# A change to a kernel

A Trainium2 kernel in raw Bass. Each change is traced through the code before it is run; then its result is given, and at the end why.

## The inputs

From the reference program:

~~~python
kernel_name = 'mk_metaformer_d1_conv_nchw2048_r4_c02cf1'
_drawn_inputs = setup_inputs
def setup_inputs(seed: int=0):
    np.random.seed(seed)
    _w = jnp.asarray
    def _rec_inputs():
        import jax
        import jax.numpy as jnp
        _gk = jax.random.key(seed)
        x = -0.0002221 + 1 * jax.random.normal(jax.random.fold_in(_gk, 1), (16, 512, 24, 8), jnp.float32)
        return x
    x = _rec_inputs()
    def _L0_conv_setup():
        import jax, jax.numpy as jnp
        from jax import lax
        import numpy as np
        B, C, H, W = (16, 512, 24, 8)
        CR = C // 8
        key = jax.random.key(seed)
        k1, k2, k3, k4 = jax.random.split(key, 4)
        x = jax.random.normal(k1, (B, C, H, W), dtype=jnp.float32)
        fc1_w = jax.random.normal(k2, (CR, C), dtype=jnp.float32) * (1.0 / np.sqrt(C))
        fc2_w = jax.random.normal(k3, (C, CR), dtype=jnp.float32) * (1.0 / np.sqrt(CR))
        sa_w = jax.random.normal(k4, (1, 2, 7, 7), dtype=jnp.float32) * 0.1
        return {'x': x, 'fc1_w': fc1_w, 'fc2_w': fc2_w, 'sa_w': sa_w}
    _L0_conv_all = _L0_conv_setup()
    _L0_conv_in = {k: v for k, v in _L0_conv_all.items() if k in ('fc1_w', 'fc2_w', 'sa_w')}
    del _L0_conv_all
    def _L0_ffn_setup():
        import jax, jax.numpy as jnp
        import numpy as np
        EPS = 1e-05
        def _bitlinear(x, w):
            rms = jax.lax.rsqrt(jnp.maximum(jnp.mean(w * w), EPS))
            w_quant = jnp.clip(jnp.round(w * rms), -1.0, 1.0) / rms
            w_quant = jax.lax.stop_gradient(w_quant - w) + w
            scale = 127.0 / jnp.maximum(jnp.max(jnp.abs(x), axis=-1, keepdims=True), EPS)
            x_quant = jnp.clip(jnp.round(x * scale), -128.0, 127.0) / scale
            x_quant = jax.lax.stop_gradient(x_quant - x) + x
            return jnp.einsum('bsd,fd->bsf', x_quant, w_quant)
        key = jax.random.key(seed)
        k1, k2, k3 = jax.random.split(key, 3)
        n_embd, d_ff = (512, 2048)
        B, S = (4, 512)
        x = jax.random.normal(k1, (B, S, n_embd), dtype=jnp.float32)
        w1 = jax.random.normal(k2, (d_ff, n_embd), dtype=jnp.float32) * 0.02
        w2 = jax.random.normal(k3, (n_embd, d_ff), dtype=jnp.float32) * 0.02
        return {'x': x, 'w1': w1, 'w2': w2}
    _L0_ffn_all = _L0_ffn_setup()
    _L0_ffn_in = {k: v for k, v in _L0_ffn_all.items() if k in ('w1', 'w2')}
    del _L0_ffn_all
    return {'x': x, 'L0_conv_fc1_w': _L0_conv_in['fc1_w'], 'L0_conv_fc2_w': _L0_conv_in['fc2_w'], 'L0_conv_sa_w': _L0_conv_in['sa_w'], 'L0_ffn_w1': _L0_ffn_in['w1'], 'L0_ffn_w2': _L0_ffn_in['w2']}
def setup_inputs(seed=0):
    import zlib
    import numpy as np
    out = dict(_drawn_inputs(seed))
    spreads = {}
    factors = {}
    for name, (base, spread) in spreads.items():
        noise = np.random.default_rng([zlib.crc32(name.encode()), seed]).standard_normal(out[name].shape)
        drawn = base * np.exp(spread * noise) if base else spread * noise
        out[name] = jnp.asarray(drawn.astype(out[name].dtype))
    for name, factor in factors.items():
        out[name] = (out[name] * factor).astype(out[name].dtype)
    return out
~~~

## The kernel

This version passes the check below. Parts that the changes do not touch are left out, as marked.

~~~python
import concourse.bass as bass
# ... lines 2 to 8 stand in the diff
    J = fc1_w.shape[0]
    KS = sa_w.shape[2]
    HALO = KS // 2
    P = 128
    IMG = H * W
    TOK = 2 * IMG
    NT = TOK // P
    NC = C // P
    NF = F // P
    FB = F // 512
    NP = B // 2
# ... lines 20 to 23 left out
    F16_ZERO = 1536.0
    MAGIC = 1.5 * 2 ** 23 + 0x6600
# ... lines 26 to 28 left out
    with ctx:
# ... lines 30 to 33 left out
        def sem(name):
            return ctx.enter_context(nc.semaphore(name))
        w1_room = sb("w1_room", [P, NF * C])
        w1_raw = w1_room[:, :].rearrange("p (k c) -> p k c", c=C)
        w2_raw = sb("w2_raw", [P, NC, F])
        w1T = sb("w1T", [P, NC, F], f16)
        w2T = sb("w2T", [P, NF, C], f16)
# ... lines 41 to 52 left out
        id16 = sb("id16", [P, P], f16)
# ... lines 54 to 66 left out
        v1 = sb("v1", [P, NT, C])
        pv = [sb(f"pv{i}", [P, NT, C]) for i in range(2)]
        t = [sb(f"t{i}", [P, NT, C]) for i in range(2)]
# ... lines 70 to 75 stand in the diff
                  for i in range(2)]
        junk = sb("junk", [P, F], bf16)
        junk_v = sb("junk_v", [P, F], bf16)
# ... lines 79 to 112 left out
        q2 = [sb(f"q2_{i}", [P, 1]) for i in range(2)]
        s2 = [sb(f"s2_{i}", [P, 1]) for i in range(2)]
        ps_h = [pb(f"ps_h{i}", [P, 512]) for i in range(2)]
        ps_t = [pb(f"ps_t{i}", [P, 1024], f16) for i in range(2)]
        ps_o = pb("ps_o", [P, 512])
        front = [pb(f"front{i}", [P, 512]) for i in range(2)]
# ... lines 119 to 125 stand in the diff
        ms_ps = ps_o[:, 4 * P - 2:4 * P]
        ROW_COLS = 3 * 2 * W
        BAND_ROWS = ROWS + 2 * HALO
        PER_BANK = 512 // ROW_COLS
        band_ps = [(0, PER_BANK, ps_h[0][:, 0:PER_BANK * ROW_COLS]),
                   (PER_BANK, PER_BANK, ps_h[1][:, 0:PER_BANK * ROW_COLS]),
# ... lines 132 to 158 left out
        w_turned = sem("w_turned")
# ... lines 160 to 165 left out
        xt_ready = sem("xt_ready")
# ... lines 167 to 189 left out
        xq_turned = sem("xq_turned")
        xq_ready = sem("xq_ready")
        h_done = sem("h_done")
# ... lines 193 to 199 stand in the diff
        res_turned = sem("res_turned")
        out_ready = sem("out_ready")
        block = ctx.enter_context(nc.Block())
        class Pair:
            def __init__(self, c):
                self.c, self.par = c, c % 2
            def at(self, k, more=0):
                return k * self.c + more
            def half(self, k, more=0):
                return k * (self.c // 2) + more
            def plus(self, d):
                return Pair(self.c + d)
        class Tile:
            def __init__(self, pair, s):
                self.pair, self.s = pair.plus(s // NT), s % NT
# ... lines 215 to 220 stand in the diff
        def copied(k, n):
            for semaphore, banks in ((w_copied_v, BY_VECTOR), (w_copied_s, BY_SCALAR)):
                if n in banks[k]:
                    return semaphore, k * len(banks[0]) + banks[k].index(n) + 1
        def wait(eng, semaphore, value):
            if value > 0:
                eng.wait_ge(semaphore, value)
        def weight_block(k, n, m):
            return (m // 2, 2 * n + m % 2) if k == 0 else (n // 2, n % 2 * 8 + m)
        def weight_dst(k, n):
            if k == 0:
                return w1T[:, :, 2 * n * P:(2 * n + 2) * P]
            return w2T[:, n % 2 * 8:(n % 2 + 1) * 8, tile_cols(n // 2)]
        def weight_src(k, n):
            return ps_t[n % 2][:, :].rearrange("p (a b) -> p a b", b=2 * P if k == 0 else P)
# ... lines 236 to 241 left out
        def low_halves(ap):
            return ap.bitcast(f16).rearrange("p (c two) -> p c two", two=2)[:, :, 0]
        def tile_cols(s):
            return slice(s * P, (s + 1) * P)
        @block.sync
        def _(sp):
            def load_x(pair, source=None):
                wait(sp, x_turned, pair.at(NT, -NT))
                for i in range(2):
                    src = x_v[pair.at(2, i) if source is None else source * 2 + i]
                    sp.dma_start(x_in[pair.par][:, :, i * IMG:(i + 1) * IMG], src).then_inc(x_loaded[pair.par], 16)
            def store_out(pair):
                for i in range(2):
                    wait(sp, out_ready, pair.at(NT, 2 + i))
                    sp.dma_start(out_v[pair.at(2, i)], out_sb[pair.par][:, :, i * IMG:(i + 1) * IMG]).then_inc(out_stored[pair.par], 16)
            for par in range(2):
                sp.sem_inc(out_stored[par], 32)
            sp.wait_ge(taps_zeroed, 1)
            for wi in range(W):
                first = max(0, wi + HALO - (W - 1))
                last = min(KS - 1, wi + HALO)
                slot = (W - 1) - (wi + HALO - first)
                sp.dma_start(taps_rev[wi:TAPS:W, :, slot:slot + last - first + 1],
                             sa_w[0, :, :, first:last + 1].rearrange("c d k -> d c k")).then_inc(taps_loaded, 16)
            w1_v = w1.rearrange("(k p) c -> p k c", p=P)
            w2_v = w2.rearrange("(k p) f -> p k f", p=P)
            for i in range(4):
                sp.dma_start(w1_raw[:, 4 * i:4 * i + 4, :], w1_v[:, 4 * i:4 * i + 4, :]).then_inc(w1_loaded[i], 16)
            load_x(Pair(1))
# ... lines 271 to 285 stand in the diff
        def _(pool):
            made = [0]
            def step(ins):
# ... lines 289 to 291 left out
            for m in (id32, id16, idb):
# ... lines 293 to 297 left out
            for m in (id32, id16, idb):
# ... lines 299 to 312 left out
            def round_weights(k, raw):
                pool.wait_ge(w_rms_ready, k + 1)
                for i in (1, 3):
                    part = quarter(k, raw, i)
                    pool.tensor_scalar(part, part, w_rms[:, k:k + 1], MAGIC, ALU.mult, ALU.add).then_inc(w_odd_rounded, 1)
# ... lines 318 to 327 left out
            def rstd(out_ap, tmp, var, eps, n, signal):
                chain.link(pool.tensor_scalar(tmp, var, eps, 1.0, ALU.add, ALU.mult))
                pool.tensor_tensor(out_ap, tmp, half_pow[:, 0:n], ALU.pow).then_inc(signal, 1)
            def normalise1(pair, *tiles):
                cols = slice(tiles[0], tiles[-1] + 1)
                wait(pool, stats1_ready, pair.at(NT, tiles[-1] + 1))
                chain.link(pool.tensor_scalar(ve1[:, cols], mv1[:, cols, 1], LN_EPS1, 1.0, ALU.add, ALU.mult))
                chain.mark(pool.tensor_tensor(rs1[:, cols], ve1[:, cols], half_pow[:, cols], ALU.pow))
                chain.link(pool.tensor_scalar(minus_mean[:, cols], mv1[:, cols, 0], -1.0, 0.0, ALU.mult, ALU.add))
                wait(pool, v1_turned, pair.at(NC))
                wait(pool, scaled, pair.at(NT))
                for s in tiles:
                    pool.tensor_scalar(v1[:, s, :], xt[pair.par][:, s, :], minus_mean[:, s:s + 1], rs1[:, s:s + 1],
                                       ALU.add, ALU.mult).then_inc(normed, 1)
# ... lines 342 to 344 left out
                rstd(rs2[tile.par][:, :], ve2[:, :], mv2[tile.par][:, 1:2], LN_EPS2, 1, rs2_ready)
            def round_x(tile):
                wait(pool, q1_ready, tile.at(1, 1))
# ... lines 348 to 356 stand in the diff
            normalise1(Pair(1), 0, 1, 2)
            rstd2(Tile(Pair(0), 0))
            round_x(Tile(Pair(0), 0))
            weight_rms(1)
            round_weights(1, w2_raw)
            rstd2(Tile(Pair(0), 1))
            round_x(Tile(Pair(0), 1))
            round_g(Tile(Pair(0), 0))
            rstd2(Tile(Pair(0), 2))
            round_x(Tile(Pair(0), 2))
            round_g(Tile(Pair(0), 1))
            normalise1(Pair(2), 0, 1, 2)
            def body(pair, attend, normalise):
                for s in range(NT):
                    if normalise:
                        rstd2(Tile(pair.plus(1), s))
                        round_x(Tile(pair.plus(1), s))
                    if attend and s == NT - 1:
                        normalise1(pair.plus(3), 0)
                    if normalise or s < NT - 2:
                        round_g(Tile(pair, s + 2))
                if attend:
                    normalise1(pair.plus(3), 1, 2)
            for c in range(6):
                body(Pair(c), True, True)
            body(Pair(6), False, True)
            body(Pair(7), False, False)
        @block.scalar
        def _(act):
            for i in range(2):
                act.dma_start(x_in[0][:, :, i * IMG:(i + 1) * IMG], x_v[i]).then_inc(x_loaded[0], 16)
            act.dma_start(fc1_raw[:, :], fc1_w).then_inc(fc_loaded, 16)
            act.dma_start(fc2_raw[:, :, :], fc2_w.rearrange("(k p) j -> p k j", p=P)).then_inc(fc_loaded, 16)
            def copy(out_ap, in_ap, signal, func=ACT.Copy, **more):
                act.activation(out_ap, in_ap, func, **more).then_inc(signal, 1)
            def copy_x(tile, bank):
                wait(act, x_turned, tile.at(1, 1))
                wait(act, q1_ready, tile.at(1, 1 - 2 * NT))
                copy(xt[tile.pair.par][:, tile.s, :], front[bank][:, :], xt_ready)
            def token_mean(pair, k, bank):
# ... lines 397 to 399 left out
                for i in range(2):
                    wait(act, mean_ready, pair.at(2 * NC, 2 * k + i - 1))
                    copy(junk_m[:, i, :], front[bank][:, i * IMG:(i + 1) * IMG], mean_ready, scale=1.0 / IMG,
                         accum_out=pooled[:, k, 2 + i:3 + i])
            def gate_channels(pair):
                wait(act, fc2_done, pair.at(1, 1))
                wait(act, ca_ready, pair.at(1))
                copy(ca_tanh[:, :, :], fc2_ps, ca_tanh_ready, ACT.Tanh, scale=0.5)
            def copy_caT(pair):
                wait(act, ca_turned, pair.at(1, 1))
                wait(act, ca_spread, pair.at(NT))
                copy(caT[:, :], caT_ps[0:6, :], caT_ready)
            def sum_channels(tile):
# ... lines 413 to 415 left out
                copy(junk_p[:, :], pv[tile.pair.par][:, tile.s, :], summed, scale=1.0 / C,
                     accum_out=ch_stat[tile.pair.par][:, tile.s, 0:1])
            def gate_tokens(pair):
                wait(act, conv_sum_ready, pair.at(1, 1))
                copy(sg_tanh[pair.par][:, :], conv_sum[:, :], sg_tanh_ready, ACT.Tanh, scale=0.5)
            def copy_xq(tile, bank):
                wait(act, xq_turned, tile.at(1, 1))
                wait(act, h_done, tile.at(FB, FB - NT * FB))
                copy(xq[tile.pair.par][:, tile.s, :, :],
# ... lines 425 to 431 stand in the diff
                    wait(act, h_done, tile.at(FB, b + 1))
# ... lines 433 to 444 stand in the diff
                wait(act, out_stored[tile.pair.par], tile.pair.half(32, 32))
                copy(out_sb[tile.pair.par][:, :, tile_cols(tile.s)],
                     front[bank][:, :].rearrange("p (k q) -> p k q", k=NC), out_ready)
            def squares(k, raw, loaded, turns):
                for turn in turns:
                    i = [i for i in range(4) if i not in SQUARES_BY_VECTOR[k]][turn]
                    act.wait_ge(loaded[i], 16)
                    wait(act, squares_done, 3 * k + turn)
                    dst = junk[:, :].rearrange("p (a b) -> p a b", b=C) if k == 0 else junk[:, :]
                    copy(dst, quarter(k, raw, i), squares_done, ACT.Square, accum_out=w_sq[:, k, i:i + 1])
            def copy_weights(k, banks):
                for n in banks:
                    act.wait_ge(w_turned, 8 * k + n + 1)
                    copy(weight_dst(k, n), weight_src(k, n), w_copied_s, ACT.Tanh, scale=16.0,
                         bias=sharp_bias[:, 0:1])
            pair0, pair1, pair2 = Pair(0), Pair(1), Pair(2)
# ... lines 461 to 463 left out
            copy(fc1T[:, :, :], ps_o[:, 0:NC * J].rearrange("p (k j) -> p k j", k=NC), fc_ready)
            act.wait_ge(fc_turned, 2)
            copy(fc2T[:, :], front[1][0:J, :], fc_ready)
# ... lines 467 to 480 left out
            squares(1, w2_raw, w2_loaded, (0,))
            copy_xq(Tile(pair0, 0), 0)
            token_mean(pair1, 0, 1)
            squares(1, w2_raw, w2_loaded, (1,))
            gelu(Tile(pair0, 0), None, h_start, (0, 1))
            token_mean(pair1, 1, 1)
            token_mean(pair1, 2, 0)
            gelu(Tile(pair0, 0), None, h_start, (2, 3))
# ... lines 489 to 497 left out
            gelu(Tile(pair0, 1), None, h_start, (0,))
            sum_channels(Tile(pair1, 1))
            gelu(Tile(pair0, 1), None, h_start, (1,))
            sum_channels(Tile(pair1, 2))
            gelu(Tile(pair0, 1), None, h_start, (2, 3))
            copy_hq(Tile(pair0, 0))
            copy_x(Tile(pair2, 0), 1)
            copy_xq(Tile(pair0, 2), 0)
            copy_x(Tile(pair2, 1), 1)
            copy_x(Tile(pair2, 2), 0)
            def body(pair, attend, normalise):
                nxt, att, fresh = pair.plus(1), pair.plus(2), pair.plus(3)
                gelu(Tile(pair, 2), nxt if normalise else None)
                copy_hq(Tile(pair, 1), Tile(pair, 0), OUT_BANK[0])
                if attend:
                    token_mean(att, 0, V1_BANK[0])
                    token_mean(att, 1, V1_BANK[1])
                if normalise:
                    copy_xq(Tile(nxt, 0), XQ_BANK[0])
                if attend:
                    token_mean(att, 2, V1_BANK[2])
                if normalise:
                    gelu(Tile(nxt, 0))
                copy_hq(Tile(pair, 2), Tile(pair, 1), OUT_BANK[1])
                if attend:
                    token_mean(att, 3, V1_BANK[3])
                if normalise:
                    copy_xq(Tile(nxt, 1), XQ_BANK[1])
                if attend:
                    gate_channels(att)
                    copy_x(Tile(fresh, 0), X_BANK[0])
                    copy_x(Tile(fresh, 1), X_BANK[1])
                if normalise:
                    gelu(Tile(nxt, 1), blocks=(0, 1, 2))
                if attend:
                    copy_caT(att)
                if normalise:
                    gelu(Tile(nxt, 1), blocks=(3,))
                    copy_hq(Tile(nxt, 0))
                if attend:
                    sum_channels(Tile(att, 0))
                copy_out(Tile(pair, 2), OUT_BANK[2])
                if attend:
                    sum_channels(Tile(att, 1))
                    sum_channels(Tile(att, 2))
                if normalise:
                    copy_xq(Tile(nxt, 2), XQ_BANK[2])
                if attend:
                    copy_x(Tile(fresh, 2), X_BANK[2])
            for c in range(6):
                body(Pair(c), True, True)
            body(Pair(6), False, True)
            body(Pair(7), False, False)
        @block.vector
        def _(dve):
            class Chain:
                def __init__(self):
                    self.done = 0
                def link(self, ins):
                    self.done += 1
# ... lines 558 to 562 left out
                def wait(self):
                    dve.wait_ge(vector_step, self.done)
# ... lines 565 to 569 left out
            def channel_stats(pair, *tiles):
                for s in tiles:
                    wait(dve, xt_ready, pair.at(NT, s + 1))
# ... lines 573 to 584 left out
            def hidden(pair):
# ... lines 586 to 588 left out
                dve.tensor_tensor(hid[:, :], hid_r[:, 0:2], hid_r[:, 2:4], ALU.add).then_inc(hid_ready, 1)
            def split_gate(pair):
                wait(dve, ca_tanh_ready, pair.at(1, 1))
                wait(dve, ca_turned, pair.at(1))
                link(dve.tensor_scalar(ca[:, :, :], ca_tanh[:, :, :], 0.5, 0.5, ALU.mult, ALU.add))
# ... lines 594 to 598 left out
            def scale_channels(tile, bank):
                wait(dve, ca_spread, tile.at(1, 1))
                wait(dve, normed, tile.at(1, 1))
                dve.tensor_tensor_reduce(out=pv[tile.pair.par][:, tile.s, :], in0=v1[:, tile.s, :],
                                         in1=front[bank][:, :], scale=1.0, scalar=-3.0e38, op0=ALU.mult,
# ... lines 604 to 615 left out
            def sum_conv(pair):
                wait(dve, conv_done, pair.at(1, 1))
                wait(dve, sg_tanh_ready, pair.at(1))
                dve.tensor_reduce(conv_sum[:, :], conv_ps, AX.X, ALU.add).then_inc(conv_sum_ready, 1)
            def token_gate(pair):
                wait(dve, sg_tanh_ready, pair.at(1, 1))
                link(dve.tensor_scalar(sg[pair.par][:, :], sg_tanh[pair.par][:, :], 0.5, 0.5, ALU.mult, ALU.add))
            def add_attention(tile):
# ... lines 624 to 626 left out
                wait(dve, xt_ready, tile.at(1, 1))
                wait(dve, res_ready, tile.at(1, 1 - NT))
                link(dve.scalar_tensor_tensor(t_tile, pv[par][:, s, :], sg[par][:, s:s + 1],
                                              xt[par][:, s, :], ALU.mult, ALU.add))
# ... lines 631 to 633 left out
            def centre(tile):
# ... lines 635 to 645 left out
                wait(dve, g_ready, tile.at(FB, FB - NT * FB))
                link(dve.tensor_scalar(s1[par][:, s:s + 1], lim1[:, :], w_unit[:, 0:1], None, ALU.mult))
                wait(dve, cen_rounded, tile.at(1, -1))
                dve.tensor_scalar(q1[tile.par][:, :], rec1[:, :], r, 127.0, ALU.mult, ALU.mult).then_inc(q1_ready, 1)
            def hidden_max(tile, i):
                wait(dve, g_ready, tile.at(FB, (i + 1) * FB // 2))
                chain.mark(dve.tensor_reduce(amax2[:, i:i + 1], g[tile.par][:, i * F // 2:(i + 1) * F // 2], AX.X,
                                             ALU.max, apply_absolute_value=True))
            def hidden_scale(tile):
# ... lines 655 to 661 left out
                wait(dve, g_rounded, tile.at(1, -1))
                dve.reciprocal(q2[tile.par][:, :], lim127[:, :]).then_inc(q2_ready, 1)
            def tile_first(tile):
                return tile.at() == 0
            def add_ffn(tile):
                wait(dve, o_done, tile.at(1, 1))
                wait(dve, q2_ready, tile.at(1, 1))
                dve.scalar_tensor_tensor(res[tile.par][:, :], ps_o[:, :], s2[tile.par][:, 0:1],
                                         t[tile.pair.par][:, tile.s, :], ALU.mult, ALU.add).then_inc(res_ready, 1)
# ... lines 671 to 677 left out
            def weight_sum(k):
                dve.wait_ge(squares_done, 3 + 2 * k)
                dve.tensor_reduce(w_sum[:, k:k + 1], w_sq[:, k, :], AX.X, ALU.add).then_inc(w_sum_ready, 1)
# ... lines 681 to 683 left out
            def round_weights(k, raw):
                dve.wait_ge(w_rms_ready, k + 1)
                for i in (0, 2):
                    part = quarter(k, raw, i)
                    dve.tensor_scalar(part, part, w_rms[:, k:k + 1], MAGIC, ALU.mult, ALU.add).then_inc(w_even_rounded, 1)
                link(dve.reciprocal(w_unit[:, k:k + 1], w_rms[:, k:k + 1]))
                dve.tensor_scalar(w_unit[:, k:k + 1], w_unit[:, k:k + 1], 1.0 / 127.0, None,
                                  ALU.mult).then_inc(w_unit_ready, 1)
            def copy_weights(k, banks):
                for n in banks:
                    dve.wait_ge(w_turned, 8 * k + n + 1)
# ... lines 695 to 698 left out
                    dve.tensor_scalar(dst, dst, -F16_ZERO, None, ALU.add).then_inc(w_copied_v, 1)
# ... lines 700 to 709 left out
            def make_bands():
# ... lines 711 to 718 left out
                for lo, hi, parts in ((0, H - ROWS, slice(0, SPLIT)), (H - ROWS, ROWS, slice(SPLIT, P))):
                    dve.tensor_copy(mid_v[parts, :, lo:hi, :],
                                    band_v[parts, :, ROWS + lo:ROWS + hi, :]).then_inc(band_ready, 1)
            dve.memset(inv_n[:, :], 1.0 / (F * C)).then_inc(masks_ready, 1)
            dve.memset(sharp_bias[:, :], -16.0 * F16_ZERO).then_inc(masks_ready, 1)
            pair0, pair1, pair2 = Pair(0), Pair(1), Pair(2)
# ... lines 725 to 747 left out
            squares(1, w2_raw, w2_loaded)
# ... lines 749 to 752 left out
            round_weights(1, w2_raw)
# ... lines 754 to 769 left out
            hidden_max(Tile(pair0, 1), 1)
            split_stats(pair1)
            hidden_scale(Tile(pair0, 1))
            channel_stats(pair2, 0, 1, 2)
            sum_conv(pair1)
            aggregate(pair2, 0, 1, 2)
            def body(pair, attend, normalise):
                nxt, att, fresh = pair.plus(1), pair.plus(2), pair.plus(3)
                add_ffn(Tile(pair, 0))
                if normalise:
                    token_gate(nxt)
                    add_attention(Tile(nxt, 0))
                    centre(Tile(nxt, 0))
                if attend:
                    token_max(att, 0, V1_BANK[0])
                hidden_max(Tile(pair, 2), 0)
                if attend:
                    token_max(att, 1, V1_BANK[1])
                hidden_max(Tile(pair, 2), 1)
                hidden_scale(Tile(pair, 2))
                if attend:
                    token_max(att, 2, V1_BANK[2])
                add_ffn(Tile(pair, 1))
                if normalise:
                    add_attention(Tile(nxt, 1))
                    centre(Tile(nxt, 1))
                if attend:
                    token_max(att, 3, V1_BANK[3])
                if normalise:
                    hidden_max(Tile(nxt, 0), 0)
                    hidden_max(Tile(nxt, 0), 1)
                if attend:
                    hidden(att)
                if normalise:
                    hidden_scale(Tile(nxt, 0))
                add_ffn(Tile(pair, 2))
                if normalise:
                    add_attention(Tile(nxt, 2))
                if attend:
                    split_gate(att)
                if normalise:
                    centre(Tile(nxt, 2))
                    hidden_max(Tile(nxt, 1), 0)
                if attend:
                    scale_channels(Tile(att, 0), CA_BANK[0])
                    scale_channels(Tile(att, 1), CA_BANK[1])
                    channel_stats(fresh, 0)
                    scale_channels(Tile(att, 2), CA_BANK[2])
                    aggregate(fresh, 0)
                if normalise:
                    hidden_max(Tile(nxt, 1), 1)
                if attend:
                    split_stats(att)
                if normalise:
                    hidden_scale(Tile(nxt, 1))
                if attend:
                    channel_stats(fresh, 1, 2)
                    sum_conv(att)
                    aggregate(fresh, 1, 2)
            for c in range(6):
                body(Pair(c), True, True)
            body(Pair(6), False, True)
            body(Pair(7), False, False)
        @block.tensor
        def _(pe):
            def turn_x(tile, bank, freed):
                wait(pe, x_loaded[tile.pair.par], tile.pair.half(32, 32))
                wait_all(pe, freed)
                for k in range(NC):
                    last = pe.transpose(front[bank][:, tile_cols(k)], x_in[tile.pair.par][:, k, tile_cols(tile.s)],
                                        id32[:, :])
                last.then_inc(x_turned, 1)
                return [(xt_ready, tile.at(1, 1))]
            def turn_v1(pair, k, bank, freed):
                wait(pe, normed, pair.at(NT, NT))
                wait_all(pe, freed)
                for s in range(NT):
                    last = pe.transpose(front[bank][:, tile_cols(s)], v1[:, s, tile_cols(k)], id32[:, :])
                last.then_inc(v1_turned, 1)
                return [(mean_ready, pair.at(2 * NC, 2 * k + 2))]
            def fc1(pair):
# ... lines 851 to 853 left out
                for k in range(NC):
                    last = pe.matmul(fc1_ps, fc1T[:, k, :], pooled[:, k, :], start=(k == 0), stop=(k == NC - 1))
                last.then_inc(fc1_done, 1)
            def fc2(pair):
                wait(pe, hid_ready, pair.at(1, 1))
                for k in range(NC):
                    last = pe.matmul(fc2_ps[:, k, :], fc2T[:, tile_cols(k)], hid[:, :], start=True, stop=True)
                last.then_inc(fc2_done, 1)
            def turn_ca(pair):
                wait(pe, ca_ready, pair.at(1, 1))
                for k in range(NC):
                    last = pe.transpose(caT_ps[0:6, tile_cols(k)],
                                        ca_split[:, k, :, :].rearrange("p i j -> p (i j)"), idb[:, :])
                last.then_inc(ca_turned, 1)
            def spread_ca(tile, bank, freed):
                wait(pe, caT_ready, tile.pair.at(1, 1))
                wait_all(pe, freed)
                pe.matmul(front[bank][:, :], img_pick[:, tile_cols(tile.s)], caT[:, :], start=True,
                          stop=True).then_inc(ca_spread, 1)
                return [(scaled, tile.at(1, 1))]
            def conv(pair):
                wait(pe, stat_ready, pair.at(1, 1))
                for o in range(NT):
                    near = [i for i in range(NT) if abs(i - o) <= 1]
                    terms = [(i, ch, j) for i in near for ch in range(2) for j in range(3)]
                    for n, (i, ch, j) in enumerate(terms):
                        rows = ROWS * (o - i + 1)
                        mat = band_mid[:, j, ch] if i == o == 1 else band[:, j, ch, rows:rows + ROWS]
                        last = pe.matmul(conv_ps[:, o, :], mat.rearrange("p r w -> p (r w)"), stat_split[:, i, ch, :],
                                         start=(n == 0), stop=(n == len(terms) - 1))
                last.then_inc(conv_done, 1)
            def turn_xq(tile, bank, freed):
                wait(pe, cen_rounded, tile.at(1, 1))
                wait_all(pe, freed)
                q = low_halves(cen[tile.par][:, :])
                for k in range(NC):
                    last = pe.transpose(front16[bank][:, tile_cols(k)], q[:, tile_cols(k)], id16[:, :])
                last.then_inc(xq_turned, 1)
# ... lines 892 to 918 stand in the diff
                        last = pe.matmul(ps_o[:, :], hq[tile.par][:, k, :], w2T[:, k, :],
                                         start=(k == 0), stop=(k == NF - 1))
                    if i == 3:
                        last.then_inc(o_done, 1)
            def turn_res(tile, bank, freed):
                wait(pe, res_ready, tile.at(1, 1))
                wait_all(pe, freed)
                for k in range(NC):
                    last = pe.transpose(front[bank][:, tile_cols(k)], res[tile.par][:, tile_cols(k)], id32[:, :])
                last.then_inc(res_turned, 1)
                return [(out_ready, tile.at(1, 1))]
# ... lines 930 to 935 left out
            def turn_weights(k, raw, banks):
                for n in banks:
# ... lines 938 to 941 left out
                    for m in range(8):
                        c, f = weight_block(k, n, m)
                        src = raw[:, f, tile_cols(c)] if k == 0 else raw[:, c, tile_cols(f)]
                        last = pe.transpose(ps_t[n % 2][:, tile_cols(m)], low_halves(src), id16[:, :])
                    last.then_inc(w_turned, 1)
            def turn_fc():
                pe.wait_ge(fc_loaded, 32)
                for k in range(NC):
                    last = pe.transpose(ps_o[:, k * J:(k + 1) * J], fc1_raw[:, tile_cols(k)], id32[0:J, 0:J])
                last.then_inc(fc_turned, 1)
                pe.wait_ge(xt_ready, 2)
                for k in range(NC):
                    last = pe.transpose(front[1][0:J, tile_cols(k)], fc2_raw[:, k, :], id32[:, :])
                last.then_inc(fc_turned, 1)
                return [(fc_ready, 2)]
            def place_bands():
                pe.wait_ge(taps_ready, 1)
                for row, n, dst in band_ps:
                    for i in range(n):
                        start = DIAG0 - W * (row + i - 2 * HALO)
                        last = pe.matmul(dst[:, i * ROW_COLS:(i + 1) * ROW_COLS], diagonal[:, start:start + P],
                                         taps_split[:, :, :, :].rearrange("k j c w -> k (j c w)"), start=True, stop=True)
                last.then_inc(band_placed, 1)
# ... lines 965 to 967 left out
            pair0, pair1, pair2 = Pair(0), Pair(1), Pair(2)
# ... lines 969 to 980 left out
            fc2(pair0)
# ... lines 982 to 996 left out
            ffn_in(Tile(pair0, 0), h_start, (0,))
# ... lines 998 to 1000 left out
            ffn_in(Tile(pair0, 0), h_start, (1,))
            ffn_in(Tile(pair0, 0), h_start, (2,))
            b = turn_v1(pair1, 3, 1, b)
            ffn_in(Tile(pair0, 0), h_start, (3,))
            turn_weights(1, w2_raw, (0, 1, 2))
            fc1(pair1)
            turn_weights(1, w2_raw, (3,))
            fc2(pair1)
            turn_weights(1, w2_raw, (4,))
            a = turn_xq(Tile(pair0, 1), 0, a)
            turn_weights(1, w2_raw, (5,))
            turn_ca(pair1)
            turn_weights(1, w2_raw, (6,))
            b = spread_ca(Tile(pair1, 0), 1, b)
            a = spread_ca(Tile(pair1, 1), 0, a)
            turn_weights(1, w2_raw, (7,))
            ffn_in(Tile(pair0, 1), h_start, (0,))
# ... lines 1018 to 1024 stand in the diff
            b = turn_x(Tile(pair2, 1), 1, b)
            ffn_out(Tile(pair0, 0), (2, 3))
            a = turn_x(Tile(pair2, 2), 0, a)
            conv(pair1)
            def body(pair, attend, normalise):
                nxt, att, fresh = pair.plus(1), pair.plus(2), pair.plus(3)
                a = [(xq_ready, pair.at(NT, NT))]
                b = [(xt_ready, att.at(NT, NT))] if normalise else [(out_ready, pair.at(NT))]
# ... lines 1033 to 1039 stand in the diff
                ffn_out(Tile(pair, 1), (0, 1))
                if attend:
                    a = turn_v1(att, 1, V1_BANK[1], a)
                ffn_out(Tile(pair, 1), (2,))
                if normalise:
                    b = turn_xq(Tile(nxt, 0), XQ_BANK[0], b)
                ffn_out(Tile(pair, 1), (3,))
                if attend:
# ... lines 1048 to 1054 stand in the diff
                ffn_out(Tile(pair, 2), (0, 1))
                ffn_out(Tile(pair, 2), (2,))
                if normalise:
                    b = turn_xq(Tile(nxt, 1), XQ_BANK[1], b)
                if attend:
                    fc1(att)
                ffn_out(Tile(pair, 2), (3,))
                if attend:
                    a = turn_x(Tile(fresh, 0), X_BANK[0], a)
                    fc2(att)
                    b = turn_x(Tile(fresh, 1), X_BANK[1], b)
                if normalise:
                    ffn_in(Tile(nxt, 1), blocks=(0, 1, 2))
                if attend:
# ... lines 1069 to 1075 stand in the diff
                if normalise and attend:
                    ffn_out(Tile(nxt, 0), (0,))
                a = turn_res(Tile(pair, 2), OUT_BANK[2], a)
                if attend:
                    b = spread_ca(Tile(att, 2), CA_BANK[2], b)
                if normalise:
                    ffn_out(Tile(nxt, 0), (1, 2) if attend else (0, 1, 2))
                    a = turn_xq(Tile(nxt, 2), XQ_BANK[2], a)
                    ffn_out(Tile(nxt, 0), (3,))
                if attend:
                    b = turn_x(Tile(fresh, 2), X_BANK[2], b)
                    conv(att)
            for c in range(6):
                body(Pair(c), True, True)
            body(Pair(6), False, True)
            body(Pair(7), False, False)
_INS = ["x", "L0_conv_fc1_w", "L0_conv_fc2_w", "L0_conv_sa_w", "L0_ffn_w1", "L0_ffn_w2"]
def kernel(**inputs):
    import numpy as _np
    import concourse.bacc as _bacc
    from concourse import mybir as _mybir
    from concourse.bass_utils import run_bass_kernel_spmd as _run
# ... lines 1098 to 1104 left out
    args.append(nc.dram_tensor("out_0", shape, _mybir.dt.float32, kind="ExternalOutput").ap())
# ... lines 1106 to 1108 left out
~~~

## The check

Each version is built for the chip and then run in the instruction-level simulator with its race detector on. The run must end, and the outputs must be finite and agree with the reference within bounds. A version can fail by a data race, a semaphore race, a deadlock, NaN or inf, wrong values, a read of memory that it has not written, or a refusal by the build. The simulator fills memory that was never written with NaN and refuses most reads of bytes that still belong to an earlier tile.

## Change 1, to the kernel above

~~~diff
--- before.py
+++ after.py
@@ -2,7 +2,7 @@
 from concourse import mybir
 from contextlib import ExitStack
 def metaformer_kernel(nc, x, fc1_w, fc2_w, sa_w, w1, w2, out):
-    f32, f16, bf16 = mybir.dt.float32, mybir.dt.float16, mybir.dt.bfloat16
+    f32, f16, bf16, i16 = mybir.dt.float32, mybir.dt.float16, mybir.dt.bfloat16, mybir.dt.int16
     ALU, ACT, AX = mybir.AluOpType, mybir.ActivationFunctionType, mybir.AxisListType
     B, C, H, W = x.shape
     F = w1.shape[0]
@@ -70,6 +70,9 @@
         cen = [sb(f"cen{i}", [P, C]) for i in range(2)]
         xq = [sb(f"xq{i}", [P, NT, NC, P], f16) for i in range(2)]
         g = [w1_room[:, i * F:(i + 1) * F] for i in range(2)]
+        g_int = [w2_raw[:, 0, i * F // 2:(i + 1) * F // 2].bitcast(i16) for i in range(2)]
+        hq_int = [w2_raw[:, 1, i * F // 2:(i + 1) * F // 2].bitcast(i16).rearrange("p (k q) -> p k q", q=P)
+                  for i in range(2)]
         hq = [sb(f"hq{i}", [P, NF, P], f16) for i in range(2)]
         res = [sb(f"res{i}", [P, C]) for i in range(2)]
         out_sb = [w1_room[:, 2 * F + i * NC * TOK:2 * F + (i + 1) * NC * TOK].rearrange("p (k t) -> p k t", k=NC)
@@ -119,7 +122,7 @@
         small = pb("small", [P, 512])
         front16 = [b[:, :].bitcast(f16) for b in front]
         h_start = [ps_h[0][:, :], ps_h[1][:, :], ps_h[0][:, :], ps_h[1][:, :]]
-        h_loop = [ps_h[0][:, :], ps_h[1][:, :], ps_t[1][:, :].bitcast(f32), ps_h[0][:, :]]
+        h_loop = [ps_h[0][:, :], ps_h[1][:, :], ps_t[0][:, :].bitcast(f32), ps_t[1][:, :].bitcast(f32)]
         fc1_ps = small[0:J, 16:20]
         fc2_ps = small[:, 32:32 + 2 * NC].rearrange("p (k i) -> p k i", i=2)
         conv_ps = small[:, 48:48 + 3 * NT].rearrange("p (o j) -> p o j", j=3)
@@ -193,7 +196,7 @@
         g_ready = sem("g_ready")
         q2_ready = sem("q2_ready")
         g_rounded = sem("g_rounded")
-        h_turned = sem("h_turned")
+        h_turned = [[sem(f"h_turned{i}_{half}") for half in range(2)] for i in range(2)]
         hq_ready = sem("hq_ready")
         o_done = sem("o_done")
         res_ready = sem("res_ready")
@@ -215,6 +218,8 @@
                 self.par = (self.pair.par * NT + self.s) % 2
             def at(self, k=1, more=0):
                 return self.pair.at(NT * k, self.s * k + more)
+            def turns(self, more=0):
+                return 16 * (self.at() // 2 + 1 + more)
         SQUARES_BY_VECTOR = [(2,), (2, 3)]
         BY_VECTOR = [(1, 3), (1, 5)]
         BY_SCALAR = [[n for n in range(8) if n not in BY_VECTOR[k]] for k in range(2)]
@@ -271,15 +276,26 @@
             for i in range(4):
                 sp.dma_start(w2_raw[:, i, :], w2_v[:, i, :]).then_inc(w2_loaded[i], 16)
             load_x(Pair(2))
-            for c in range(4):
-                load_x(Pair(c + 3))
+            def turn_h(tile):
+                wait(sp, w_turned, 12)
+                wait(sp, g_rounded, tile.at(1, 1))
+                wait(sp, hq_ready, tile.at(2, -2))
+                for half in range(2):
+                    cols = slice(half * NF // 2, (half + 1) * NF // 2)
+                    sp.dma_start_transpose(hq_int[tile.par][:, cols, :],
+                                           g_int[tile.par][:, half * F // 2:(half + 1) * F // 2]
+                                           ).then_inc(h_turned[tile.par][half], 16)
+            turn_h(Tile(Pair(0), 0))
+            turn_h(Tile(Pair(0), 1))
+            for c in range(NP):
+                turn_h(Tile(Pair(c), 2))
+                if c < NP - 3:
+                    load_x(Pair(c + 3))
+                if c < NP - 1:
+                    turn_h(Tile(Pair(c + 1), 0))
                 store_out(Pair(c))
-            load_x(Pair(7))
-            store_out(Pair(4))
-            load_x(Pair(8), source=NP - 2)
-            store_out(Pair(5))
-            store_out(Pair(6))
-            store_out(Pair(7))
+                if c < NP - 1:
+                    turn_h(Tile(Pair(c + 1), 1))
             for par in range(2):
                 sp.wait_ge(out_stored[par], 32 * NP // 2 + 32)
         @block.gpsimd
@@ -348,9 +364,12 @@
                 c = cen[tile.par]
                 pool.tensor_scalar(c[:, :], c[:, :], q1[tile.par][:, 0:1], MAGIC, ALU.mult, ALU.add).then_inc(cen_rounded, 1)
             def round_g(tile):
+                wait(pool, w_turned, 10)
                 wait(pool, q2_ready, tile.at(1, 1))
-                c = g[tile.par]
-                pool.tensor_scalar(c[:, :], c[:, :], q2[tile.par][:, 0:1], MAGIC, ALU.mult, ALU.add).then_inc(g_rounded, 1)
+                for half in range(2):
+                    wait(pool, h_turned[tile.par][half], tile.turns(-1))
+                pool.tensor_scalar(g_int[tile.par], g[tile.par][:, :], q2[tile.par][:, 0:1], None,
+                                   ALU.mult).then_inc(g_rounded, 1)
             normalise1(Pair(0), 0, 1, 2)
             weight_rms(0)
             round_weights(0, w1_raw)
@@ -425,7 +444,7 @@
                      front16[bank][:, 0:C].rearrange("p (k q) -> p k q", k=NC), xq_ready, bias=-F16_ZERO)
             def gelu(tile, gate=None, banks=h_loop, blocks=range(FB)):
                 wait(act, q1_ready, tile.at(1, 1))
-                wait(act, h_turned, tile.at(2, -2))
+                wait(act, g_rounded, tile.at(1, -1))
                 for b in blocks:
                     if b == 0 and gate:
                         gate_tokens(gate)
@@ -433,12 +452,12 @@
                     copy(g[tile.par][:, b * 512:(b + 1) * 512], banks[b], g_ready, ACT.Gelu,
                          scale=s1[tile.pair.par][:, tile.s:tile.s + 1])
             def copy_hq(tile, out_tile=None, out_bank=None):
-                for i in range(4):
-                    wait(act, h_turned, tile.at(2, i // 2 + 1))
-                    copy(hq[tile.par][:, i * NF // 4:(i + 1) * NF // 4, :],
-                         ps_t[i // 2][:, i % 2 * 512:(i % 2 + 1) * 512].rearrange("p (k q) -> p k q", q=P),
-                         hq_ready, bias=-F16_ZERO)
-                    if i == 1 and out_tile:
+                wait(act, o_done, tile.at(1, -1))
+                for half in range(2):
+                    wait(act, h_turned[tile.par][half], tile.turns())
+                    cols = slice(half * NF // 2, (half + 1) * NF // 2)
+                    copy(hq[tile.par][:, cols, :], hq_int[tile.par][:, cols, :], hq_ready)
+                    if half == 0 and out_tile:
                         copy_out(out_tile, out_bank)
             def copy_out(tile, bank):
                 wait(act, res_turned, tile.at(1, 1))
@@ -892,27 +911,15 @@
                 return [(xq_ready, tile.at(1, 1))]
             def ffn_in(tile, banks=h_loop, blocks=range(FB)):
                 wait(pe, xq_ready, tile.at(1, 1))
-                free = {0: 0, 3: 1} if banks is h_loop else {b: b - 1 for b in range(FB)}
                 for b in blocks:
-                    if b in free:
-                        wait(pe, g_ready, tile.at(FB, free[b]))
+                    wait(pe, g_ready, tile.at(FB, b - (3 if banks is h_loop else 1)))
                     for k in range(NC):
                         last = pe.matmul(banks[b], xq[tile.pair.par][:, tile.s, k, :],
                                          w1T[:, k, b * 512:(b + 1) * 512], start=(k == 0), stop=(k == NC - 1))
                     last.then_inc(h_done, 1)
-            def turn_hq(tile, last_in=None):
-                wait(pe, g_rounded, tile.at(1, 1))
-                q = low_halves(g[tile.par][:, :])
-                for i in range(2):
-                    wait(pe, hq_ready, tile.at(4, 2 * i - 2))
-                    if i == 1 and last_in:
-                        wait(pe, g_ready, last_in.at(FB, 3))
-                    for k in range(NF // 2):
-                        last = pe.transpose(ps_t[i][:, tile_cols(k)], q[:, tile_cols(i * NF // 2 + k)], id16[:, :])
-                    last.then_inc(h_turned, 1)
             def ffn_out(tile, quarters):
                 for i in quarters:
-                    wait(pe, hq_ready, tile.at(4, i + 1))
+                    wait(pe, hq_ready, tile.at(2, i // 2 + 1))
                     if i == 0:
                         wait(pe, res_ready, tile.at(1, 0))
                     for k in range(i * NF // 4, (i + 1) * NF // 4):
@@ -1018,7 +1025,6 @@
             b = spread_ca(Tile(pair1, 2), 1, b)
             ffn_in(Tile(pair0, 1), h_start, (1, 2, 3))
             weights_ready(1)
-            turn_hq(Tile(pair0, 0))
             b = turn_x(Tile(pair2, 0), 1, b)
             ffn_out(Tile(pair0, 0), (0, 1))
             a = turn_xq(Tile(pair0, 2), 0, a)
@@ -1033,7 +1039,6 @@
                 if attend:
                     a = a + b
                 ffn_in(Tile(pair, 2))
-                turn_hq(Tile(pair, 1), Tile(pair, 2))
                 a = turn_res(Tile(pair, 0), OUT_BANK[0], a)
                 if attend:
                     b = turn_v1(att, 0, V1_BANK[0], b)
@@ -1048,7 +1053,6 @@
                     a = turn_v1(att, 2, V1_BANK[2], a)
                 if normalise:
                     ffn_in(Tile(nxt, 0))
-                turn_hq(Tile(pair, 2), Tile(nxt, 0) if normalise else None)
                 b = turn_res(Tile(pair, 1), OUT_BANK[1], b)
                 if attend:
                     a = turn_v1(att, 3, V1_BANK[3], a)
@@ -1069,7 +1073,6 @@
                     turn_ca(att)
                 if normalise:
                     ffn_in(Tile(nxt, 1), blocks=(3,))
-                    turn_hq(Tile(nxt, 0), Tile(nxt, 1))
                 if attend:
                     a = spread_ca(Tile(att, 0), CA_BANK[0], a)
                     b = spread_ca(Tile(att, 1), CA_BANK[1], b)
~~~

### Trace

1. The hunks, in order.
   - Imports: `i16` is added.
   - Buffers: `g_int[i]` aliases `w2_raw[:, 0]` and `hq_int[i]` aliases `w2_raw[:, 1]`, 2048 int16 each.
   - PSUM: `h_loop` becomes `ps_h0, ps_h1, ps_t0, ps_t1`.
   - Semaphores: `h_turned` becomes four semaphores, [parity][half].
   - `Tile.turns` is new.
   - Sync queue: `turn_h` issues two DMA transposes per tile. The order of `load_x` and `store_out` is rewritten, with `load_x` under `c < NP - 3`.
   - Pool: `round_g` writes int16 into `g_int`.
   - Scalar: `gelu` waits on `g_rounded`. `copy_hq` makes two copies from `hq_int`, and `hq_ready` counts 2 per tile.
   - Tensor: `ffn_in` has new waits, `turn_hq` is removed, `ffn_out` uses the new count, and the five calls of `turn_hq` go.

2. Sizes. B=16 gives NP=8, IMG=192, TOK=384, NT=3, NC=4, NF=16, FB=4, so there are 24 tiles. `at(k, more)` is k*idx+more with idx=3c+s, and `par` is idx%2.

3. Is `w2_raw` dead when it is reused? `weight_block(1, n, m)` gives c = n//2, so n=0,1 read row 0 and n=2,3 read row 1. These raise `w_turned` to 10 and 12. `wait(pool, w_turned, 10)` precedes the write of row 0, and `wait(sp, w_turned, 12)` precedes the write of row 1. The rounding writes came before those transposes. Closed.

4. `g_int` reuse. Tile 2 waits for `turns(-1)` = 16*(1+1-1) = 16 on both halves of parity 0, which is tile 0's transposes landed. Tile 23 waits for 16*11 = 176, which counts the eleven odd tiles 1 to 21. Each waits for the full 16 per DMA, as the Trainium skill on DMA completion requires. Closed.

5. `hq_int` reuse. `wait(sp, hq_ready, tile.at(2, -2))` for tile 2 is 2, both copies of tile 0. For tile 23 it is 44, tiles 0 to 21. No second DMA on one h_turned semaphore is in flight, because those copies waited for the previous one. Closed.

6. `g` reuse. `gelu` waits for `g_rounded` ≥ idx-1, so tile idx-2 has been rounded out of `g[par]`. The reads by `hidden_max` precede `q2_ready`, on which that rounding waited. Closed.

7. `hq` reuse. `wait(act, o_done, tile.at(1, -1))` covers `ffn_out` of tile idx-2. `ffn_out` waits for 2*idx + i//2 + 1, so quarters 0,1 need the first copy and 2,3 the second. Each copy covers eight k. Closed.

8. Hidden banks in steady state. Block b waits for `g_ready` ≥ 4*idx+b-3, which is block b of the previous tile, the previous user of the same bank. Is the first trip right? Tile 2, block 0 waits for 5, yet tile 1 ran with `h_start`, where blocks 0 and 2 share `ps_h0`; the last read there is count 7. Block 1 waits for 6 where 8 is needed. So the local wait is too weak.

9. Does another wait cover it? `conv(pair1)` precedes `ffn_in(Tile(pair, 2))` on the tensor queue and waits for `stat_ready` ≥ 2. On the vector queue `hidden_max(Tile(pair0, 1), 1)`, which waits for `g_ready` ≥ 8, stands before `split_stats(pair1)`. The body that raises `stat_ready` is left out, but the name and place fit. Independently, `xq_ready` ≥ 3 comes from `copy_xq(Tile(pair0, 2), 0)`, issued on the scalar queue after `gelu(Tile(pair0, 1), None, h_start, (2, 3))`, and the Trainium skill on TensorE calls that queue strict FIFO. The hazard closes.

10. `ps_t` as hidden banks: the last other users are the weight copies, before `weights_ready(1)`. Its body is left out; the removed `turn_hq` wrote both banks straight after it, and for tile 0 its only effective wait was `g_rounded` ≥ 1. After the change no transpose writes `ps_t` in the loop.

11. The DMA transpose. The elements are 2-byte, there are 128 input partitions, the destination is in SBUF, and the offsets (2048 or 4096 bytes in the row) are 32-byte aligned. It is issued from the sync queue, which is HWDGE, and it is the only transposing stream; the scalar queue issues plain loads. These meet the constraints in the Trainium skill's DMA page, though it names bf16 and fp16 as the 2-byte types and does not mention int16. It does not say whether the builder takes the three-dimensional destination `[128, 8, 128]`; the layout wanted is partition f%128, block k, token q. This stays a residual risk.

12. `round_g` relies on the fp32 to int16 conversion rounding to nearest. The Trainium skill does not say how it rounds. Magnitudes stay near 127, so there is no overflow. Another residual.

13. Now the rewritten loads. Before: `Pair(1)`, `Pair(2)`, `Pair(c + 3)` for c=0..3 (3 to 6), `Pair(7)`, and `load_x(Pair(8), source=NP - 2)`. After: `if c < NP - 3: load_x(Pair(c + 3))`, c=0..4, hence pairs 3 to 7. The load labelled `Pair(8)` is gone. Does anything still wait for it?

14. The tensor queue runs `for c in range(6): body(Pair(c), True, True)`, unchanged. For c=5, `fresh = pair.plus(3)` is `Pair(8)`, parity 0. `if attend:` leads to `turn_x(Tile(fresh, 0), X_BANK[0], a)`, whose first line is `wait(pe, x_loaded[tile.pair.par], tile.pair.half(32, 32))`. The value is 32*(8//2)+32 = 160 on `x_loaded[0]`.

15. Increments of `x_loaded[0]`: the scalar queue's two loads of pair 0 give 32; `load_x` of pairs 2, 4 and 6 gives 32 each, 128 in all. The old code added 32 for pair 8 and met 160 exactly, so an unseen increment is unlikely: pair 6's wait, 32*3+32 = 128, fits the same count. For c=4, `fresh` is pair 7 with `x_loaded[1]` ≥ 128, which pairs 1, 3, 5 and 7 supply. Only pair 8 is short.

16. What follows the stall: the tensor queue stops in body 5 before `fc2(att)` and `ffn_in(Tile(nxt, 1), ...)`. The scalar queue stops at `gate_channels(att)` on `fc2_done`. The vector queue waits at `split_gate(att)` on `ca_tanh_ready`. The sync queue cannot complete the later `turn_h` and `store_out`, and has no remaining `load_x`. Nothing can raise `x_loaded[0]`.

17. Is there an earlier cycle in the new sync order? `turn_h(0,2)` needs `g_rounded` 3, raised in Pool body 0, s=0. `load_x(3)` then follows, and `turn_x(fresh, 0)` on the tensor queue stands behind `ffn_out(Tile(pair, 2), (3,))`, which needs that transpose anyway. `turn_h(1,0)` needs only Pool body 0, s=1. `store_out(0)` needs `out_ready` 3, given by `copy_out(Tile(pair, 2), ...)`, before which the scalar queue needs tile 3's transpose at most, and that is already issued. `turn_h(1,1)` follows. Closed.

18. Weighing: slot reuse, banks and counts hold. The int16 rounding and the three-dimensional transpose destination are open but only possible faults. The missing pair 8 load is certain on every schedule: a wait for 160 with 128 available, met in body 5. The forecast is a hang.

Verdict before the run: it deadlocks (chance of passing: 3 in 100).

### Result

The version deadlocked.

~~~text
DeadlockException: Deadlock detected!
simulate(): machine quiescent with 9 timeline(s) still parked — deadlock:
  Core 0: PE is stuck at I-5245 (EventSemaphore, just before kernel.py:858): x_loaded0 (Sem100) is 128 and must be >= 160. Everything found on this core that adds to it has run; SP I-157 (DMACopy, kernel.py:257) is the last in program order.
  Core 0: SP is stuck at I-207 (DMACopy, kernel.py:261): out_ready (Sem177) is 17 and must be >= 18. ACT I-1549 (Activation, kernel.py:410) would add 1, but comes 20 instructions after I-1515, where ACT is stuck; 6 more instructions would add to it.
  Core 0: PL is stuck at I-640 (TensorScalarPtr, kernel.py:365): q1_ready (Sem161) is 20 and must be >= 21. DVE I-3034 (TensorScalarPtr, kernel.py:668) would add 1, but comes 15 instructions after I-3008, where DVE is stuck; 3 more instructions would add to it.
  Core 0: DVE is stuck at I-3008 (EventSemaphore, just before kernel.py:612): ca_tanh_ready (Sem150) is 7 and must be >= 8. ACT I-1516 (Activation, kernel.py:410) would add 1, but comes 1 instruction after I-1515, where ACT is stuck.
  Core 0: ACT is stuck at I-1515 (EventSemaphore, just before kernel.py:410): fc2_done (Sem149) is 7 and must be >= 8. PE I-5254 (Matmult, kernel.py:879) would add 1, but comes 8 instructions after I-5245, where PE is stuck.
~~~

## Trying a fix

Steps 13 to 15 found this fault: PE holds at `x_loaded0` 128 against 160, the wait of `turn_x` for `Pair(8)`. The new `if c < NP - 3:` dropped its load. The repair must restore both 16-count loads, with `source=NP - 2`, before `store_out(Pair(5))`.

~~~diff
--- before.py
+++ after.py
@@ -292,4 +292,6 @@
                 if c < NP - 3:
                     load_x(Pair(c + 3))
+                elif c == NP - 3:
+                    load_x(Pair(NP), source=NP - 2)
                 if c < NP - 1:
                     turn_h(Tile(Pair(c + 1), 0))
~~~

At c=5 two more loads bring `x_loaded[0]` from 128 to 160. Their own wait, `x_turned` at 21, covers pairs 0 to 6, the last turned in body 3, so no cycle arises. The images come from pair 6, inside `x`. The remaining risk is what the hang hid: the int16 rounding and the layout written by `dma_start_transpose` now face the comparison of outputs. A pass is likely. Chance of passing: 84 in 100.

The patched version passed the check.

The run confirms the count of 160 and a complete, correct simulated run; the patched version was not run on a chip. The patch cures the fault and gives up no part of the change, though pair 6's images are loaded again as padding. "The repair must restore both 16-count loads" is too strong: guarding every use of pair 8 would also do. The wait in `ffn_in`, weak at tile 2, could be made exact there.

## Why change 1 failed

A wait for at least a count ends only if the increments already made, with those from instructions that can still run, reach that count. The code gives this rule, and the message bears it out. The body runs ahead of the pairs: `fresh` is three pairs on, so its last use lies one pair past the inputs.

Before the change, the padding load of `Pair(8)` met that use. Nothing in the consumers was rewritten to do without it.

A chip would hang too: the Trainium skill on debugging hangs lists unsatisfiable semaphore waits as a cause.

The trace in hindsight. The forecast of a hang was right. Steps 13 to 15 decided it, and step 16 named the stalls on the tensor, scalar and vector queues.

Step 1 is false in "the five calls of `turn_hq` go": the diff removes four, one before the loop and three in `body`. Nothing later rests on that count.

Step 17 is false in "`turn_h(1,0)` needs only Pool body 0, s=1": for tile 3 it also waits for `hq_ready` ≥ 4, from `copy_hq(Tile(pair, 1))`. The transposes for that copy are already issued, so no cycle arises.

The pass of the patched version settles, for the simulator, the int16 rounding and the three-dimensional transpose destination of steps 11 and 12. That version keeps the weak wait of step 8, so the pass agrees with the cover found in step 9. The second cover there rests on the printed order of the scalar queue. Steps 3, 9 and 10 rested partly on left-out bodies.

To carry over. When a change rewrites a load schedule, compute the last wait of each consumer on the load's semaphore, including those that run ahead past the last pair, and compare it with the increments that remain.
